# A change to a kernel

A Trainium2 kernel in raw Bass. Each change is traced through the code before it is run; then its result is given, and at the end why.

## The inputs

From the reference program:

~~~python
kernel_name = 'mk_flamingo_gated_d1_seqx_r8_882a5d'
~~~

The reference program's inputs, by name, type and shape:

~~~text
x: float32 [32, 128, 128]
ctx_768: float32 [32, 77, 96]
mask_BxS_bf1: bool [32, 128]
mask_BxS2_bf1: bool [32, 77]
g_xattn: float32 [1]
g_ffn: float32 [1]
L0_xattn_Wq: float32 [128, 128]
L0_xattn_Wk: float32 [96, 128]
L0_xattn_Wv: float32 [96, 128]
L0_xattn_W_film_in: float32 [128, 256]
L0_xattn_b_film_in: float32 [256]
L0_xattn_W_film_out: float32 [128, 256]
L0_xattn_b_film_out: float32 [256]
L0_xattn_g_norm_in: float32 [128]
L0_xattn_b_norm_in: float32 [128]
L0_xattn_g_norm_out: float32 [128]
L0_xattn_b_norm_out: float32 [128]
L0_xattn_g_ffn: float32 [128]
L0_xattn_b_ffn: float32 [128]
L0_xattn_W1: float32 [128, 512]
L0_xattn_b1: float32 [512]
L0_xattn_W2: float32 [512, 128]
L0_xattn_b2: float32 [128]
L0_xattn_log_dt: float32 [128]
L0_xattn_A_re: float32 [128, 64]
L0_xattn_A_im: float32 [128, 64]
L0_xattn_C_re: float32 [128, 64]
L0_xattn_C_im: float32 [128, 64]
L0_xattn_D_skip: float32 [128]
L0_xattn_mod_gate: float32 []
L0_ffn_router_w: float32 [8, 128]
L0_ffn_w1: float32 [8, 512, 128]
L0_ffn_b1: float32 [8, 512]
L0_ffn_w2: float32 [8, 128, 512]
L0_ffn_b2: float32 [8, 128]
~~~

## The kernel

This version passes the check below. Parts that the changes do not touch are left out, as marked.

~~~python
from contextlib import ExitStack
import concourse.bass as bass
from concourse import mybir
F32 = mybir.dt.float32
F16 = mybir.dt.float16
BF16 = mybir.dt.bfloat16
I32 = mybir.dt.int32
U32 = mybir.dt.uint32
U8 = mybir.dt.uint8
ALU = mybir.AluOpType
ACT = mybir.ActivationFunctionType
AX = mybir.AxisListType
B, T, D = 32, 128, 128
G, DV = 77, 96
H, DH = 4, 32
HID = 512
CH = HID // 128
E = 8
NS = 64
GROUP = 4
N = B // GROUP
GT = GROUP * T
GG = GROUP * G
ROUNDS = 4
EPS = 1e-5
SCALE = 1.0 / float(DH) ** 0.5
MASKED = -1e30
PICKED = -3e38
LO, HI = 8, 16
NL = LO + HI
ROUND = 12582912.0
TWO_PI = 6.2831845
INV_TWO_PI = 0.15915494309189535
W_UP = 64.0
X_UP = 4.0
H_UP = 16.0
def count(i, per, k):
    return i * per + k
def wait(eng, sem, i, per, k):
    v = count(i, per, k)
    if isinstance(v, int) and v <= 0:
        return
    eng.wait_ge(sem, v)
def build(nc, t, out):
    with ExitStack() as ctx:
        def sb(name, shape, dt=F32):
            return ctx.enter_context(nc.sbuf_tensor(name, shape, dt))
        def sem(name):
            return ctx.enter_context(nc.semaphore(name))
        X = sb("X", [128, B, D])
# ... lines 51 to 54 left out
        TOEP = sb("TOEP", [128, D * T])
        toep = TOEP[:, :].rearrange("s (d t) -> s d t", d=D)
        X3 = XIN[:, :, :].rearrange("p b d -> p (b d)").bitcast(F16).rearrange("p (k t) -> p k t", k=2)
        PS = ctx.enter_context(nc.psum_tensor("PS", [128, 8, 512], F32))
        Wq = sb("Wq", [D, D])
        Wk = sb("Wk", [DV, D])
        Wv = sb("Wv", [DV, D])
        WF = sb("WF", [D, 4 * D])
# ... lines 63 to 74 stand in the diff
        W1 = sb("W1", [D, HID])
        W2 = sb("W2", [128, CH, D])
        b1 = sb("b1", [128, CH])
        b2row = sb("b2row", [1, D])
        g_ffn = sb("g_ffn", [D, 1])
# ... lines 80 to 83 left out
        film_bias = E2b[:, 0:4, :].rearrange("p e d -> p (e d)")
# ... lines 85 to 91 left out
        def scratch(width):
            nonlocal taken
            taken += width
            assert taken <= B * D
            return Y[:, :, :].rearrange("p b d -> p (b d)")[:, taken - width:taken]
        ctx_T = sb("ctx_T", [DV, GG])
# ... lines 98 to 103 left out
        KT = sb("KT", [128, GG])
        V = sb("V", [G, GROUP, D])
        V_next = sb("V_next", [G, GROUP, D])
        bias_rows = sb("bias_rows", [128, GG], BF16)
        S = scratch(H * GROUP * G).rearrange("p (h j g) -> p h j g", h=H, j=GROUP)
        left = scratch(GROUP * G).rearrange("p (j g) -> p j g", j=GROUP)
        top = sb("top", [128, ROUNDS, GROUP, 8])
        neg_max = sb("neg_max", [128, H, GROUP])
        P = scratch(H * GROUP * G).rearrange("p (h j g) -> p h j g", h=H, j=GROUP)
        A = scratch(H * GROUP * G).rearrange("p (h j g) -> p h j g", h=H, j=GROUP)
        total = sb("total", [128, H, GROUP])
        share = sb("share", [128, H, GROUP])
# ... lines 116 to 118 left out
        kg = {}
        at = 0
        for name in ("are", "aim", "cre", "cim", "ldt", "dt", "re", "tu", "th", "s2", "c2", "t0", "t1", "t2",
                     "em", "q", "nr", "ni", "xr", "xi", "P", "Q"):
            kg[name] = TOEP[:, at:at + D]
            at += D
        for name, w in (("mag", NL), ("sa", NL), ("ta", NL), ("tb", LO), ("sb", LO), ("U", LO), ("u2", LO)):
            kg[name] = TOEP[:, at:at + D * w].rearrange("p (d l) -> p d l", l=w)
            at += D * w
        assert at <= D * T
        steps_i = sb("steps_i", [128, NL], I32)
        steps = sb("steps", [128, NL])
        quarter = sb("quarter", [128, 2])
        sign2 = sb("sign2", [128, 1])
        minus1 = sb("minus1", [128, D])
        kern = sb("kern", [128, 32 * HI])
        dskip = sb("dskip", [128, 32])
# ... lines 136 to 142 stand in the diff
            S_[name] = sem(name)
        st = type("Sems", (), S_)
        def sl(i):
            return bass.ds(i * GROUP, GROUP)
        def apart(eng, i):
            if not isinstance(i, int):
                nc.vector.memset(idle[:, :], 0.0)
        PER = dict(stats=GROUP, rstd=8, norm=GROUP, pool=7, tr=1, trev=1, bias=1, qkv=3, qkvev=3, scores=H,
                   S=H, neg=H, exp=H * GROUP, sel=H, sum=H,
                   share=2, weights=1, attnT=1, attnTev=1, cT=1, cTev=1, film=GROUP, fo=GROUP, xin=2 * GROUP)
        def mean_var(eng, src, mvt, signal):
            for j in range(GROUP):
                nc.vector.bn_stats(stats[:, j, :], src(j)).then_inc(st.bn_done, 1)
            for j in range(GROUP):
                eng.wait_ge(st.bn_done, j + 1)
                nc.vector.bn_aggr(mvt[:, j, :], stats[:, j, :]).then_inc(signal, 1)
            eng.sem_clear(st.bn_done)
        def stats_a(eng, i):
            wait(eng, st.x_loaded, i, 16, 16)
            wait(eng, st.norm_a, i, GROUP, 0)
            wait(eng, st.rstd_a, i, 8, 0)
            apart(eng, i)
            mean_var(eng, lambda j: X[:, bass.ds(i * GROUP + j, 1), :], mv, st.stats_a)
        def rstd_a(eng, i):
            wait(eng, st.stats_a, i, PER["stats"], GROUP)
# ... lines 168 to 172 left out
            def step(ins):
                nonlocal k
                k += 1
                ins.then_inc(st.rstd_a, 1)
            def last():
                wait(eng, st.rstd_a, i, 8, k)
            step(nc.gpsimd.tensor_tensor(ve, var, eps[:, :], ALU.add))
# ... lines 180 to 189 left out
            step(nc.gpsimd.tensor_tensor(vr, vr, eps[:, :], ALU.add))
            last()
            step(nc.gpsimd.tensor_tensor(r2, vr, mhalf[:, :], ALU.pow))
        def norm_a(eng, i):
            wait(eng, st.rstd_a, i, 8, 4)
            wait(eng, st.pool_a, i, PER["pool"], 0)
            wait(eng, st.tr_a, i, 1, 0)
            for j in range(GROUP):
                nc.scalar.activation(xl[:, j, :], X[:, bass.ds(i * GROUP + j, 1), :], ACT.Identity,
                                     bias=rs[:, 2, j:j + 1], scale=rs[:, 1, j:j + 1]).then_inc(st.norm_a, 1)
        def affine_a(eng, i):
            wait(eng, st.norm_a, i, GROUP, GROUP)
            wait(eng, st.rstd_a, i, 8, 8)
            nc.gpsimd.tensor_copy(XL[:, sl(i), :], xl[:, :, :]).then_inc(st.pool_a, 1)
# ... lines 204 to 207 left out
            nc.gpsimd.tensor_tensor(tmp[:, :, :], tmp[:, :, :], g_in[:, :].unsqueeze(1).to_broadcast([128, GROUP, D]),
                                    ALU.mult).then_inc(st.pool_a, 1)
            wait(eng, st.pool_a, i, PER["pool"], 2 + GROUP)
            nc.gpsimd.tensor_tensor(XIN[:, sl(i), :], tmp[:, :, :],
                                    b_in[:, :].unsqueeze(1).to_broadcast([128, GROUP, D]),
                                    ALU.add).then_inc(st.pool_a, 1)
        def bias_a(eng, i):
            wait(eng, st.scores, i, H, 0)
            nc.vector.tensor_scalar(bias_rows[0:97, :], ctx_mask[0:97, bass.ds(i * GG, GG)], -MASKED, MASKED,
                                    ALU.mult, ALU.add).then_inc(st.bias_ready, 1)
        def tr_a(eng, i):
            wait(eng, st.norm_a, i, GROUP, GROUP)
            wait(eng, st.fo, i - 2, GROUP, 0)
            wait(eng, st.xin, i - 2, PER["xin"], 0)
            wait(eng, st.qkvev, i, 3, 0)
            for j in range(GROUP):
                last = nc.tensor.transpose(PS[:, 0, j * T:(j + 1) * T], xl[:, j, :], ident[:, :])
            last.then_inc(st.tr_a, 1)
        def trev_a(eng, i):
            wait(eng, st.tr_a, i, 1, 1)
            wait(eng, st.qkv, i, 3, 0)
            nc.scalar.activation(xlT[:, :], PS[:, 0, :], ACT.Copy).then_inc(st.trev_a, 1)
        def qkv_a(eng, i):
            wait(eng, st.trev_a, i, 1, 1)
            wait(eng, st.ctx_loaded, i, 16, 16)
            nc.tensor.matmul(PS[:, 1, :], Wq[:, :], xlT[:, :], start=True, stop=True).then_inc(st.qkv, 1)
            nc.tensor.matmul(PS[:, 2, 0:GG], Wk[:, :], ctx_T[:, :], start=True, stop=True).then_inc(st.qkv, 1)
            for j in range(GROUP):
                last = nc.tensor.matmul(PS[0:G, 0, j * D:(j + 1) * D], ctx_T[:, j * G:(j + 1) * G], Wv[:, :],
                                        start=True, stop=True)
            last.then_inc(st.qkv, 1)
        def qkvev_a(eng, i):
            wait(eng, st.scores, i, H, 0)
            wait(eng, st.qkv, i, 3, 1)
            nc.scalar.activation(QT[:, :], PS[:, 1, :], ACT.Copy).then_inc(st.qkvev, 1)
            wait(eng, st.qkv, i, 3, 2)
            nc.scalar.activation(KT[:, :], PS[:, 2, 0:GG], ACT.Copy).then_inc(st.qkvev, 1)
        def vev_a(eng, i):
            wait(eng, st.qkv, i, 3, 3)
# ... lines 247 to 249 left out
        def v_a(eng, i):
            wait(eng, st.cT, i, 1, 0)
            wait(eng, st.qkvev, i, 3, 3)
            nc.gpsimd.tensor_tensor(V[:, :, :], V_next[:, :, :],
                                    ones[0:G, :].unsqueeze(1).to_broadcast([G, GROUP, D]), ALU.mult).then_inc(st.v_moved, 1)
        def scores_a(eng, i, h):
# ... lines 256 to 258 left out
            wait(eng, st.S_ready, i, H, h + 1 - H)
            r = slice(h * DH, (h + 1) * DH)
            o = slice(h * DH, h * DH + 1)
            nc.tensor.matmul(PS[:, 4 + h, 0:GG], ones_bf[o, :], bias_rows[o, :], start=True, stop=False)
# ... lines 263 to 266 left out
        def s_a(eng, i, h):
            wait(eng, st.scores, i, H, h + 1)
            wait(eng, st.sel_done, i, H, h + 1 - H)
            wait(eng, st.exp_done, i, PER["exp"], (h + 1) * GROUP - PER["exp"])
            nc.scalar.activation(S[:, h, :, :].rearrange("p j g -> p (j g)"), PS[:, 4 + h, 0:GG], ACT.Copy,
                                 scale=SCALE).then_inc(st.S_ready, 1)
        def topk_a(eng, i, h):
            wait(eng, st.S_ready, i, H, h + 1)
            apart(eng, i)
            for r in range(ROUNDS):
                for j in range(GROUP):
                    if r:
                        eng.wait_ge(st.repl_done, (r - 1) * GROUP + j + 1)
                    src = left[:, j, :] if r else S[:, h, j, :]
                    nc.vector.max(top[:, r, j, :], src).then_inc(st.max_done, 1)
                for j in range(GROUP):
                    eng.wait_ge(st.max_done, r * GROUP + j + 1)
                    src = left[:, j, :] if r else S[:, h, j, :]
                    nc.vector.match_replace(left[:, j, :], top[:, r, j, :], src, PICKED).then_inc(st.repl_done, 1)
# ... lines 286 to 294 left out
            wait(eng, st.sel_done, i, H, h + 1)
            nc.vector.tensor_reduce(total[:, h, :], p, AX.X, ALU.add).then_inc(st.sum_done, 1)
            eng.sem_clear(st.max_done)
            eng.sem_clear(st.repl_done)
        def exp_a(eng, i, h):
            wait(eng, st.neg_done, i, H, h + 1)
# ... lines 301 to 304 left out
        def share_a(eng, i):
            wait(eng, st.sum_done, i, H, H)
            wait(eng, st.weights, i, 1, 0)
            nc.vector.reciprocal(share[:, :, :], total[:, :, :]).then_inc(st.share_done, 1)
# ... lines 309 to 312 left out
        def weights_a(eng, i):
            wait(eng, st.share_done, i, 2, 2)
            wait(eng, st.attnT, i, 1, 0)
            nc.gpsimd.tensor_tensor(A[:, :, :, :].rearrange("p h j g -> p (h j) g"),
                                    P[:, :, :, :].rearrange("p h j g -> p (h j) g"),
                                    share[:, :, :].rearrange("p h j -> p (h j)").unsqueeze(2)
                                    .to_broadcast([128, H * GROUP, G]), ALU.mult).then_inc(st.weights, 1)
# ... lines 320 to 357 left out
        def xin_a(eng, i, js):
            wait(eng, st.pool_a, i, PER["pool"], 3 + GROUP)
            for j in js:
                wait(eng, st.fo, i, GROUP, j + 1)
                z = XIN[:, bass.ds(i * GROUP + j, 1), :]
                nc.vector.tensor_tensor(z, z, PS[:, bank_of[j], 0:D].unsqueeze(1), ALU.mult).then_inc(st.xin, 1)
                wait(eng, st.xin, i, PER["xin"], 2 * j + 1)
                nc.vector.tensor_tensor(z, z, PS[:, bank_of[j], D:2 * D].unsqueeze(1), ALU.add).then_inc(st.xin, 1)
# ... lines 366 to 426 left out
        def steps_of(eng, body, between=()):
# ... lines 428 to 455 left out
        def norm_factors(eng, i, mvt, rst, have, signal, used):
            wait(eng, have, i, GROUP, GROUP)
            wait(eng, used, i, GROUP, 0)
            nc.gpsimd.tensor_tensor(rst[:, 0, :], mvt[:, :, 1], eps[:, :], ALU.add).then_inc(signal, 1)
# ... lines 460 to 465 left out
        def normalise(eng, i, dst, src, rst, have, signal):
            wait(eng, have, i, 4, 4)
            for j in range(GROUP):
                nc.scalar.activation(dst(j), src(j), ACT.Identity, bias=rst[:, 2, j:j + 1],
                                     scale=rst[:, 1, j:j + 1]).then_inc(signal, 1)
        def row(arr, i, j):
            return arr[:, bass.ds(i * GROUP + j, 1), :]
        def xt_b(eng, i):
# ... lines 474 to 476 left out
            nc.vector.tensor_tensor(y, y, FO[:, sl(i), 0:D], ALU.mult).then_inc(st2.xt, 1)
            wait(eng, st2.xt, i, 3, 1)
            nc.vector.tensor_tensor(y, y, FO[:, sl(i), D:2 * D], ALU.add).then_inc(st2.xt, 1)
            wait(eng, st2.xt, i, 3, 2)
            nc.vector.tensor_tensor(y, y, XL[:, sl(i), :], ALU.add).then_inc(st2.xt, 1)
# ... lines 482 to 517 left out
        def xt2_b(eng, i):
# ... lines 519 to 521 left out
            nc.vector.tensor_tensor(y, y, PS[:, 5, :].rearrange("p (j d) -> p j d", j=GROUP),
                                    ALU.add).then_inc(st2.xt2, 1)
# ... lines 524 to 529 left out
        def xb_b(eng, i):
            nc.gpsimd.tensor_tensor(X[:, sl(i), :], X[:, sl(i), :],
                                    b_out[:, :].unsqueeze(1).to_broadcast([128, GROUP, D]), ALU.add).then_inc(st2.xb, 1)
        def x1_b(eng, i):
# ... lines 534 to 538 left out
            nc.vector.tensor_tensor(X[:, sl(i), :], X[:, sl(i), :], x2n[:, :, :], ALU.add).then_inc(st2.x1, 1)
# ... lines 540 to 551 left out
        def tr3ev_b(eng, i):
# ... lines 553 to 556 left out
            nc.scalar.activation(X3[:, 0, bass.ds(i * GT, GT)], PS[:, 6, :], ACT.Copy, scale=X_UP).then_inc(st2.x3high, 1)
        def keep_b(eng, i):
            wait(eng, st2.tr3ev, i, 1, 1)
            wait(eng, st2.x3high, i, 1, 1)
            nc.vector.scalar_tensor_tensor(out=X3[:, 1, bass.ds(i * GT, GT)], in0=x3T[:, :], scalar=X_UP,
                                           in1=X3[:, 0, bass.ds(i * GT, GT)], op0=ALU.mult,
                                           op1=ALU.subtract).then_inc(st2.x3keep, 1)
# ... lines 564 to 620 left out
        b2_ones = KT[0:33, 0:T // 2].bitcast(F16)
        gate = late(B * E).rearrange("p (b e) -> p b e", e=E)
        gw = sb("gw", [128, 6, B])
        gx = late(2 * B * E).rearrange("p (k b e) -> p k b e", k=2, e=E)
# ... lines 625 to 632 left out
        def gating_dve(eng):
            n = 0
            def link(ins):
                nonlocal n
                n += 1
                ins.then_inc(st3.gate_dve, 1)
                eng.wait_ge(st3.gate_dve, n)
# ... lines 640 to 646 left out
            link(nc.vector.tensor_copy(i8f[:, :, :], i8[:, :, 0:2]))
            link(nc.vector.tensor_tensor(gx[:, 0, :, :], logits[:, :, :], m8[:, :, 0:1].to_broadcast([128, B, E]),
                                         ALU.subtract))
            link(nc.vector.tensor_tensor(gw[:, 0, :], m8[:, :, 1], m8[:, :, 0], ALU.subtract))
            eng.wait_ge(st3.gate_act, 2)
            link(nc.vector.tensor_reduce(gw[:, 2, :], gx[:, 1, :, :], AX.X, ALU.add))
            link(nc.vector.scalar_tensor_tensor(out=gw[:, 3, :], in0=gw[:, 2, :], scalar=1e-9, in1=gw[:, 1, :],
                                                op0=ALU.mult, op1=ALU.add))
            link(nc.vector.tensor_scalar(gw[:, 3, :], gw[:, 3, :], 1.0, None, ALU.add))
            link(nc.vector.reciprocal(gw[:, 4, :], gw[:, 3, :]))
            link(nc.vector.tensor_scalar(gw[:, 4, :], gw[:, 4, :], gates[:, 1:2], 1.0 / (W_UP * H_UP), ALU.mult, ALU.mult))
            link(nc.vector.tensor_tensor(gw[:, 5, :], gw[:, 4, :], gw[:, 1, :], ALU.mult))
            ids = eid[:, :].unsqueeze(1).to_broadcast([128, B, E])
            for k in range(2):
                link(nc.vector.tensor_tensor(gx[:, k, :, :], ids, i8f[:, :, k:k + 1].to_broadcast([128, B, E]),
                                             ALU.is_equal))
                link(nc.vector.tensor_tensor(gx[:, k, :, :], gx[:, k, :, :],
                                             gw[:, 4 + k, :].unsqueeze(2).to_broadcast([128, B, E]), ALU.mult))
            link(nc.vector.tensor_tensor(gate[:, :, :], gx[:, 0, :, :], gx[:, 1, :, :], ALU.add))
        def gating_act(eng):
            eng.wait_ge(st3.gate_dve, 2 * B + 3)
            nc.scalar.activation(gx[:, 1, :, :], gx[:, 0, :, :], ACT.Exp).then_inc(st3.gate_act, 1)
            nc.scalar.activation(gw[:, 1, :], gw[:, 0, :], ACT.Exp).then_inc(st3.gate_act, 1)
        def eup_c(eng, i, e):
            for c in range(CH):
                wait(eng, st3.relu, i, CH * E, CH * (e - 1) + c + 1)
                w = [E1s[:, k, e, c * 128:(c + 1) * 128] for k in range(2)]
                x = [X3[:, k, bass.ds(i * GT, GT)] for k in range(2)]
# ... lines 675 to 677 left out
        def edown_c(eng, i, e):
# ... lines 679 to 681 left out
            for j in range(GROUP):
                o = PS[:, 4 + e % 2, j * D:(j + 1) * D]
                nc.tensor.matmul(o, b2_ones, b2s[:, e, :], start=True, stop=False)
                for c in range(CH):
                    h = [hids[:, e % 2, k, c, j * T:(j + 1) * T] for k in range(2)]
# ... lines 687 to 691 left out
        def hidden_act(eng, i, e):
            wait(eng, st3.low, i, 2 * E, 2 * (e - 1))
            wait(eng, st3.edown, i, E, e - 1)
            for half in range(2):
                for c in (2 * half, 2 * half + 1):
                    wait(eng, st3.eup, i, CH * E, CH * e + c + 1)
                    nc.scalar.activation(hid32[:, e % 2, c, :], PS[:, c, :], ACT.Relu, bias=E1b[:, e, c:c + 1],
                                         scale=H_UP / (W_UP * X_UP)).then_inc(st3.relu, 1)
                wait(eng, st3.relu, i, CH * E, CH * e + 2 * half + 2)
                s = slice(2 * half, 2 * half + 2)
                nc.scalar.activation(hids[:, e % 2, 0, s, :], hid32[:, e % 2, s, :], ACT.Copy).then_inc(st3.high, 1)
        def low_dve(eng, i, e):
            wait(eng, st3.edown, i, E, e - 1)
            for half in range(2):
                wait(eng, st3.high, i, 2 * E, 2 * e + half + 1)
                s = slice(2 * half, 2 * half + 2)
                nc.vector.tensor_tensor(hids[:, e % 2, 1, s, :], hid32[:, e % 2, s, :], hids[:, e % 2, 0, s, :],
                                        ALU.subtract).then_inc(st3.low, 1)
        def acc_dve(eng, i, e):
            wait(eng, st3.edown, i, E, e + 1)
            wait(eng, st3.eacc, i, GROUP * E, GROUP * e)
            for j in range(GROUP):
                x = X[:, bass.ds(i * GROUP + j, 1), :]
                nc.vector.scalar_tensor_tensor(out=x, in0=PS[:, 4 + e % 2, j * D:(j + 1) * D].unsqueeze(1),
                                               scalar=gate[:, bass.ds(i * GROUP + j, 1), e], in1=x,
                                               op0=ALU.mult, op1=ALU.add).then_inc(st3.eacc, 1)
# ... lines 718 to 727 left out
        def dve_c(eng, i, has_prev, has_next):
            for e in range(E):
                after = following(i, e, has_next)
                if after:
                    low_dve(eng, *after)
                acc_dve(eng, i, e)
# ... lines 734 to 739 stand in the diff
                body(eng, i, True, True)
            body(eng, N - 1, True, False)
        def split_act(eng, k):
            if k == 0:
                eng.wait_ge(st.loads_moe, 16 * 4)
                nc.scalar.activation(E1s[:, 0, :, :], E1, ACT.Copy, scale=W_UP).then_inc(st3.split_high, 1)
            else:
                eng.wait_ge(st3.split_low, 1)
                nc.scalar.activation(E2s_flat[:, 0, :, :], E2, ACT.Copy, scale=W_UP).then_inc(st3.split_high, 1)
        def split_dve(eng, k):
            src, dst = ((E1, E1s), (E2, E2s_flat))[k]
            if k == 0:
                eng.wait_ge(st.loads_moe, 16 * 4)
# ... lines 753 to 757 left out
                nc.vector.tensor_scalar(b2s[0:1, :, :], E2b[0:1, :, :], W_UP, None, ALU.mult).then_inc(st3.bias_prep, 1)
                nc.vector.scalar_tensor_tensor(out=b2s[32:33, :, :], in0=E2b[32:33, :, :], scalar=W_UP, in1=b2_high,
                                               op0=ALU.mult, op1=ALU.subtract).then_inc(st3.bias_prep, 1)
            eng.wait_ge(st3.split_high, k + 1)
            nc.vector.scalar_tensor_tensor(out=dst[:, 1, :, :], in0=src, scalar=W_UP, in1=dst[:, 0, :, :],
# ... lines 763 to 791 stand in the diff
            sp.wait_ge(st.kg_dve, KG_DVE)
            for q in range(4):
                sp.dma_start(bass.AP(tensor=kpad, offset=T - 1 + 32 * q * 2 * T, ap=[[HI, LO], [2 * T, 32], [1, HI]]),
                             kern[32 * q:32 * q + LO, :].rearrange("a (d b) -> a d b", b=HI)
                             ).then_inc(st.kpad_written, 16)
            sp.wait_ge(st.kpad_written, 16 * 5)
            for q in range(8):
                c = D // 8
                sp.dma_start(toep[:, q * c:(q + 1) * c, :],
                             bass.AP(tensor=kpad, offset=q * c * 2 * T, ap=[[1, T], [2 * T, c], [1, T]])
                             ).then_inc(st.toep_loaded, 16)
            with sp.Fori(3, N) as i:
                load(i)
            sp.wait_ge(st.conv, 8)
            sp.dma_start(E1, t["E1"]).then_inc(st.loads_moe, 16)
            sp.dma_start(E2, t["E2"]).then_inc(st.loads_moe, 16)
            for r in (0, 32):
                sp.dma_start(E2b[r:r + 1, :, :].rearrange("p e d -> p (e d)"), t["E2b"]).then_inc(st.loads_moe, 16)
            with sp.Fori(0, N) as i:
                wait(sp, st3.eacc, i, GROUP * E, GROUP * E)
                sp.dma_start(out[:, sl(i), :], X[:, sl(i), :]).then_inc(st3.stored, 16)
            sp.wait_ge(st3.stored, 16 * N)
        @block.gpsimd
        def _(pool):
            nc.gpsimd.memset(ident[:, :], 0.0).then_inc(st.consts, 1)
            nc.gpsimd.memset(ones[:, :], 1.0).then_inc(st.consts, 1)
            nc.gpsimd.memset(mhalf[:, :], -0.5).then_inc(st.consts, 1)
            nc.gpsimd.memset(zero[:, :], 0.0).then_inc(st.consts, 1)
            nc.gpsimd.memset(eps[:, :], EPS).then_inc(st.consts, 1)
            nc.gpsimd.memset(anti[:, :], 0.0).then_inc(st.consts, 1)
            nc.gpsimd.iota(steps_i[:, 0:LO], [[HI, LO]], base=0, channel_multiplier=0).then_inc(st.consts, 1)
            nc.gpsimd.iota(steps_i[:, LO:NL], [[1, HI]], base=0, channel_multiplier=0).then_inc(st.consts, 1)
            nc.gpsimd.iota(eid_i[:, :], [[1, E]], base=0, channel_multiplier=0).then_inc(st.consts, 1)
            pool.wait_ge(st.consts, 9)
            nc.gpsimd.affine_select(out=ident[:, :], in_=ident[:, :], compare_op=ALU.not_equal, fill=1.0, base=0,
                                    pattern=[[-1, 128]], channel_multiplier=1).then_inc(st.consts, 1)
            nc.gpsimd.affine_select(out=anti[:, :], in_=anti[:, :], compare_op=ALU.not_equal, fill=1.0, base=-127,
                                    pattern=[[1, 128]], channel_multiplier=1).then_inc(st.consts, 1)
            nc.gpsimd.tensor_copy(steps[:, :], steps_i[:, :]).then_inc(st.consts, 1)
            nc.gpsimd.tensor_copy(eid[:, :], eid_i[:, :]).then_inc(st.consts, 1)
# ... lines 832 to 838 stand in the diff
            pool.wait_ge(st2.prep_pool, 4)
            steps_of(pool, pool_b)
# ... lines 841 to 853 stand in the diff
            act.dma_start(b2row[:, :], t["b2"]).then_inc(st.loads_mlp, 16)
            act.dma_start(g_ffn[:, :], t["g_ffn"]).then_inc(st.loads_mlp, 16)
# ... lines 856 to 886 stand in the diff
                act.wait_ge(st.rev, g + 1)
                nc.scalar.activation(XIN[:, g * GROUP:(g + 1) * GROUP, :], PS[:, g, :].rearrange(
                    "p (j d) -> p j d", j=GROUP), ACT.Copy).then_inc(st.rev_act, 1)
            for q in range(0, 8, 2):
                act.wait_ge(st.conv, q + 1)
                nc.scalar.activation(Y[:, :, 16 * q:16 * q + 16], PS[:, q, :].rearrange("p (d b) -> p b d", b=B),
                                     ACT.Copy).then_inc(st.y_ready, 1)
            n1_b(act, 0)
            tr1ev_b(act, 0)
            steps_of(act, act_b, (lambda: split_act(act, 0), lambda: split_act(act, 1)))
# ... lines 897 to 903 stand in the diff
            steps_c(act, act_c)
        @block.vector
        def _(dve):
            nc.vector.memset(ctx_mask[:, :], 0).then_inc(st.masks_clear, 1)
            nc.vector.memset(dskip[:, :], 0.0).then_inc(st.masks_clear, 1)
            nc.vector.memset(ones_bf[:, :], 1.0).then_inc(st.masks, 1)
            nc.vector.memset(minus1[:, :], -1.0).then_inc(st.masks, 1)
            for p, first, second, two in ((0, 0.25, 0.0, 2.0), (64, 0.0, 0.25, -2.0)):
# ... lines 912 to 919 stand in the diff
            nc.vector.memset(film_row[:, 0, :], 0.0).then_inc(st.film_params, 1)
            nc.vector.memset(part_ones[:, :], 1.0).then_inc(st.film_params, 1)
            for r in (0, 32):
                b = film_bias[r:r + 1, :]
                nc.vector.tensor_scalar(b, b, mod[r:r + 1, :], None, ALU.mult).then_inc(st.film_params, 1)
            dve.wait_ge(st.film_params, 5)
            for r in (0, 32):
                for k in range(2):
                    b = film_bias[r:r + 1, 2 * k * D:(2 * k + 1) * D]
                    nc.vector.tensor_scalar(b, b, 1.0, None, ALU.add).then_inc(st.film_params, 1)
            dve.wait_ge(st.film_params, 9)
            for r in (0, 32):
                nc.vector.tensor_copy(film_row[r:r + 1, r // 32, :], film_bias[r:r + 1, :]).then_inc(st.film_params, 1)
# ... lines 933 to 976 stand in the diff
            tt("t0", "em", "t0", ALU.mult)
            tt("nr", "t0", "q", ALU.subtract)
            tt("t1", "s2", "c2", ALU.mult)
            ts("t0", "em", 1.0, ALU.add, 2.0, ALU.mult)
            tt("ni", "t0", "t1", ALU.mult)
            tt("t0", "cre", "nr", ALU.mult)
            tt("t1", "cim", "ni", ALU.mult)
            tt("xr", "t0", "t1", ALU.subtract)
# ... lines 985 to 994 stand in the diff
            tt("t0", "t0", "t2", ALU.mult)
            link(nc.vector.tensor_scalar(kg["P"], kg["t0"], sign2[:, :], None, ALU.mult))
            tt("t0", "xi", "are", ALU.mult)
            tt("t1", "xr", "aim", ALU.mult)
# ... lines 999 to 1004 stand in the diff
                                         ALU.mult))
            link(nc.vector.tensor_tensor(kg["u2"], kg["sb"], kg["Q"].unsqueeze(2).to_broadcast([128, D, LO]), ALU.mult))
            link(nc.vector.tensor_tensor(kg["U"], kg["U"], kg["u2"], ALU.add))
# ... lines 1008 to 1013 stand in the diff
                dve.wait_ge(st.kg_dve, 4)
                k0 = kern[:, :].rearrange("a (d b) -> a d b", b=HI)[:, :, 0]
                for q in range(4):
                    o = slice(32 * q, 32 * q + LO)
                    nc.vector.tensor_tensor(k0[o, :], k0[o, :], dskip[o, :], ALU.add).then_inc(st.kg_dve, 1)
# ... lines 1019 to 1021 left out
            nc.vector.tensor_scalar(g_out[:, :], g_out[:, :], gates[:, 0:1], None, ALU.mult).then_inc(st2.prep_pool, 1)
            nc.vector.tensor_scalar(b_out[:, :], b_out[:, :], gates[:, 0:1], None, ALU.mult).then_inc(st2.prep_pool, 1)
# ... lines 1024 to 1031 left out
            dve.wait_ge(st2.prep_pe, 1)
            nc.vector.tensor_tensor(b1p[:, :], b1[:, :], PS[:, 7, 0:CH], ALU.add).then_inc(st2.prep_pool, 1)
            nc.vector.memset(zero[:, 0:1], 0.0).then_inc(st2.prep_pool, 1)
            xt_b(dve, 0)
            steps_of(dve, dve_b, (lambda: split_dve(dve, 0), lambda: split_dve(dve, 1)))
            x1_b(dve, N - 1)
# ... lines 1038 to 1052 stand in the diff
            pe.wait_ge(st.kg_chain, KG_CHAIN)
            for d in range(D):
                q, r = d // 32, d % 32
                last = nc.tensor.matmul(PS[32 * q:32 * q + LO, 3, r * HI:(r + 1) * HI], kg["U"][:, d, :],
                                        kg["sa"][:, d, LO:NL], start=True, stop=True, skip_group_check=True)
            last.then_inc(st.kg_mm, 1)
            pe.wait_ge(st.film_params, 12)
            steps_of(pe, pe_a, (lambda: pe.wait_ge(st.kg_dve, 4),))
# ... lines 1061 to 1066 left out
            pe.wait_ge(st.S_ready, N * H)
# ... lines 1068 to 1070 left out
            pe.wait_ge(st.rev_act, N // 2)
            pe.wait_ge(st.rev_dve, N // 2)
            for d in range(D):
                q, r = d // 16, d % 16
                last = nc.tensor.matmul(PS[:, q, r * B:(r + 1) * B], toep[:, d, :], XIN[:, :, d], start=True, stop=True)
# ... lines 1076 to 1082 stand in the diff
            tr1_b(pe, 0)
            pe.wait_ge(st2.prep_pool, 4)
            pe.wait_ge(st2.prep_act, 1)
            steps_of(pe, pe_b)
            tr3_b(pe, N - 1)
# ... lines 1088 to 1094 left out
def kernel(**inputs):
    import numpy as np
    import concourse.bacc as bacc
    from concourse.bass_utils import run_bass_kernel_spmd
    a = {k: np.asarray(v) for k, v in inputs.items()}
    p = "L0_xattn_"
    row = lambda v: v.reshape(1, -1)
    data = {
        "x": a["x"].transpose(1, 0, 2),
        "ctx": a["ctx_768"].transpose(2, 0, 1).reshape(DV, B * G),
# ... lines 1105 to 1120 stand in the diff
        "E2": a["L0_ffn_w2"].reshape(E, D, CH, 128).transpose(3, 0, 2, 1).reshape(128, E, HID),
        "E2b": row(a["L0_ffn_b2"]),
    }
    nc = bacc.Bacc("TRN2", target_bir_lowering=False, num_devices=1)
    arrays, t = {}, {}
    for name, v in data.items():
        v = np.ascontiguousarray(v)
        arrays[f"in_{name}"] = v
        t[name] = nc.dram_tensor(f"in_{name}", v.shape, mybir.dt.from_np(v.dtype), kind="ExternalInput").ap()
    out = nc.dram_tensor("out", (T, B, D), F32, kind="ExternalOutput").ap()
    build(nc, t, out)
    r = run_bass_kernel_spmd(nc, [arrays], core_ids=[0])
    return np.ascontiguousarray(r.results[0]["out"].transpose(1, 0, 2))
~~~

## The check

Each version is built for the chip and then run in the instruction-level simulator with its race detector on. The run must end, and the outputs must be finite and agree with the reference within bounds. A version can fail by a data race, a semaphore race, a deadlock, NaN or inf, wrong values, a read of memory that it has not written, or a refusal by the build. The simulator fills memory that was never written with NaN and refuses most reads of bytes that still belong to an earlier tile. The race detector takes semaphore waits and drains, with what follows from them, as order. Queue order serves between TensorE's matmuls and transposes, except in the row-tile case below; on another engine it does not order a compute instruction's write after an earlier compute instruction's read, whatever the distance. It also counts as data races, when nothing orders them, two engines on one PSUM bank and 32-partition quadrant, reads included; two matmuls from different row tiles of one tiling mode into one bank and quadrant; and two Pool instructions in which different Q7 cores both read or both write the same 16 partitions, the cores being counted from each operand's start partition. A wait on an engine's compute instruction covers its earlier compute instructions. Most reads of SBUF or PSUM bytes last written under another tensor's name are refused, padding included.

## Change 1, to the kernel above

~~~diff
--- before.py
+++ after.py
@@ -63,12 +63,10 @@
         film_row = sb("film_row", [33, 2, 4 * D], F16)
         part_ones = sb("part_ones", [33, T], F16)
         ones_bf = sb("ones_bf", [128, T], BF16)
-        mod = sb("mod", [128, 1])
-        g_in = sb("g_in", [128, D])
-        b_in = sb("b_in", [128, D])
-        g_out = sb("g_out", [128, D])
-        b_out = sb("b_out", [128, D])
-        gates = sb("gates", [128, 2])
+        row_params = sb("row_params", [128, 4 * D + 3])
+        g_in, b_in, g_out, b_out = (row_params[:, k * D:(k + 1) * D] for k in range(4))
+        mod = row_params[:, 4 * D:4 * D + 1]
+        gates = row_params[:, 4 * D + 1:4 * D + 3]
         text_mask = sb("text_mask", [128, B], U8)
         text_w = sb("text_w", [128, B])
         ctx_mask = sb("ctx_mask", [128, B * G], U8)
@@ -136,7 +134,7 @@
         zero = sb("zero", [128, 128])
         kpad = nc.dram_tensor("kpad", [D, 2 * T], F32, kind="Internal")
         S_ = {}
-        for name in """loads_first loads_kernel loads_mlp loads_moe x_loaded ctx_loaded bn_done consts kg_chain kg_dve kg_act
+        for name in """loads_first loads_kernel loads_skip kg_mag loads_mlp loads_moe x_loaded ctx_loaded bn_done consts kg_chain kg_dve kg_act
             kg_mm kpad_written toep_loaded masks masks_clear v_moved rev rev_act rev_dve film_params stats_a rstd_a norm_a pool_a tr_a trev_a bias_ready qkv
             qkvev scores S_ready max_done repl_done neg_done exp_done sel_done sum_done share_done weights attnT
             attnTev cT cTev film fo xin conv y_ready""".split():
@@ -734,6 +732,8 @@
         def act_c(eng, i, has_prev, has_next):
             for e in range(E):
                 hidden_act(eng, i, e)
+                if isinstance(i, int) and i == 0 and e == 0:
+                    gating_act(eng)
         def steps_c(eng, body):
             body(eng, 0, False, True)
             with eng.Fori(1, N - 1) as i:
@@ -763,29 +763,26 @@
                                            op0=ALU.mult, op1=ALU.subtract).then_inc(st3.split_low, 1)
         kpad_ap = kpad.ap()
         KG_DVE = 8
-        KG_CHAIN = 54
+        KG_CHAIN = 53
         block = ctx.enter_context(nc.Block())
         @block.sync
         def _(sp):
+            def load(i):
+                wait(sp, st.x_loaded, i, 16, 0)
+                sp.dma_start(X[:, sl(i), :], t["x"][:, sl(i), :]).then_inc(st.x_loaded, 16)
+                wait(sp, st.qkv, i, 3, 0)
+                sp.dma_start(ctx_T[:, :], t["ctx"][:, bass.ds(i * GG, GG)]).then_inc(st.ctx_loaded, 16)
+            load(0)
             for src, dst in ((t["Wq"], Wq[:, :]), (t["Wk"], Wk[:, :]), (t["Wv"], Wv[:, :])):
                 sp.dma_start(dst, src).then_inc(st.loads_first, 16)
             sp.wait_ge(st.masks_clear, 1)
             for h in range(H):
                 sp.dma_start(ctx_mask[h * DH:h * DH + 1, :], t["ctx_mask"]).then_inc(st.loads_first, 16)
             sp.dma_start(text_mask[:, :], t["text_mask"]).then_inc(st.loads_first, 16)
-            for dst, src in ((g_in, t["g_in"]), (b_in, t["b_in"]), (mod, t["mod"])):
-                sp.dma_start(dst[:, :], src.to_broadcast([128, src.shape[1]])).then_inc(st.loads_first, 16)
-            for k, name in enumerate(("WFi", "WFo")):
-                sp.dma_start(WF[:, k * 256:(k + 1) * 256], t[name]).then_inc(st.loads_first, 16)
-            for k, name in enumerate(("bFi", "bFo")):
-                for r in (0, 32):
-                    sp.dma_start(film_bias[r:r + 1, k * 256:(k + 1) * 256], t[name]).then_inc(st.loads_first, 16)
-            def load(i):
-                wait(sp, st.x_loaded, i, 16, 0)
-                sp.dma_start(X[:, sl(i), :], t["x"][:, sl(i), :]).then_inc(st.x_loaded, 16)
-                wait(sp, st.qkv, i, 3, 0)
-                sp.dma_start(ctx_T[:, :], t["ctx"][:, bass.ds(i * GG, GG)]).then_inc(st.ctx_loaded, 16)
-            for i in range(3):
+            sp.dma_start(WF[:, :], t["WF"]).then_inc(st.loads_first, 16)
+            for r in (0, 32):
+                sp.dma_start(film_bias[r:r + 1, :], t["bF"]).then_inc(st.loads_first, 16)
+            for i in (1, 2):
                 load(i)
             sp.wait_ge(st.consts, 9)
             sp.dma_start(kpad_ap[:, 0:T - 1], zero[:, 0:T - 1]).then_inc(st.kpad_written, 16)
@@ -832,7 +829,7 @@
             pool.wait_ge(st.consts, 13)
             pool.wait_ge(st.masks, 8)
             rstd_a(pool, 0)
-            pool.wait_ge(st.loads_first, 16 * 17)
+            pool.wait_ge(st.loads_first, 16 * 12)
             affine_a(pool, 0)
             steps_of(pool, pool_a)
             norm_factors(pool, 0, mv1, rs1, st2.s1, st2.r1, st2.n1)
@@ -841,13 +838,14 @@
             norm_factors(pool, N - 1, mv3, rs3, st2.s3, st2.r3, st2.n3)
         @block.scalar
         def _(act):
-            for dst, src in ((kg["are"], "are"), (kg["aim"], "aim"), (kg["cre"], "cre"), (kg["cim"], "cim")):
-                for half in range(2):
-                    act.dma_start(dst[half * NS:(half + 1) * NS, :], t[src]).then_inc(st.loads_kernel, 16)
+            act.dma_start(TOEP[:, 0:4 * D], t["AC"]).then_inc(st.loads_kernel, 16)
             act.dma_start(kg["ldt"], t["ldt"].to_broadcast([128, D])).then_inc(st.loads_kernel, 16)
+            act.dma_start(row_params[:, :], t["row_params"].to_broadcast([128, 4 * D + 3])).then_inc(st.loads_first, 16)
             act.wait_ge(st.masks_clear, 2)
             for q in range(4):
-                act.dma_start(dskip[32 * q:32 * q + 1, :], t["dskip"][:, 32 * q:32 * q + 32]).then_inc(st.loads_kernel, 16)
+                act.dma_start(dskip[32 * q:32 * q + 1, :], t["dskip"][:, 32 * q:32 * q + 32]).then_inc(st.loads_skip, 16)
+            act.wait_ge(st.loads_kernel, 16 * 2)
+            nc.scalar.activation(kg["dt"], kg["ldt"], ACT.Exp).then_inc(st.kg_act, 1)
             act.dma_start(W1[:, :], t["W1"]).then_inc(st.loads_mlp, 16)
             act.dma_start(W2[:, :, :], t["W2"]).then_inc(st.loads_mlp, 16)
             act.dma_start(b1[:, :], t["b1"]).then_inc(st.loads_mlp, 16)
@@ -856,31 +854,24 @@
             act.dma_start(b_ffn[:, :], t["b_ffn"]).then_inc(st.loads_mlp, 16)
             act.dma_start(RW[:, :], t["RW"]).then_inc(st.loads_mlp, 16)
             act.dma_start(E1b[:, :, :], t["E1b"]).then_inc(st.loads_mlp, 16)
-            for k, (dst, src) in enumerate(((g_out[:, :], "g_out"), (b_out[:, :], "b_out"), (gates[:, 0:1], "gx"),
-                                            (gates[:, 1:2], "gf"))):
-                act.dma_start(dst, t[src].to_broadcast([128, t[src].shape[1]])).then_inc(st.loads_mlp, 16)
-            act.wait_ge(st.loads_kernel, 16 * 13)
-            nc.scalar.activation(kg["dt"], kg["ldt"], ACT.Exp).then_inc(st.kg_act, 1)
+            act.wait_ge(st.kg_chain, 1)
+            nc.scalar.activation(kg["th"], kg["re"], ACT.Tanh, scale=0.5).then_inc(st.kg_act, 1)
+            for k, l in enumerate([HI * a for a in range(LO)] + list(range(HI))):
+                nc.scalar.activation(kg["mag"][:, :, k], kg["re"], ACT.Exp, scale=float(l)).then_inc(st.kg_mag, 1)
+            act.wait_ge(st.kg_chain, 16)
+            for name in ("s2", "c2", "sa", "sb"):
+                nc.scalar.activation(kg[name], kg[name], ACT.Sin, scale=TWO_PI).then_inc(st.kg_act, 1)
             norm_a(act, 0)
             trev_a(act, 0)
             qkvev_a(act, 0)
             vev_a(act, 0)
-            act.wait_ge(st.kg_chain, 1)
-            nc.scalar.activation(kg["th"], kg["re"], ACT.Tanh, scale=0.5).then_inc(st.kg_act, 1)
-            act.wait_ge(st.kg_chain, 10)
-            nc.scalar.activation(kg["mag"], kg["mag"], ACT.Exp).then_inc(st.kg_act, 1)
-            act.wait_ge(st.kg_chain, 17)
-            nc.scalar.activation(kg["s2"], kg["s2"], ACT.Sin, scale=TWO_PI).then_inc(st.kg_act, 1)
-            nc.scalar.activation(kg["c2"], kg["c2"], ACT.Sin, scale=TWO_PI).then_inc(st.kg_act, 1)
-            nc.scalar.activation(kg["sa"], kg["sa"], ACT.Sin, scale=TWO_PI).then_inc(st.kg_act, 1)
-            nc.scalar.activation(kg["sb"], kg["sb"], ACT.Sin, scale=TWO_PI).then_inc(st.kg_act, 1)
             for h in range(3):
                 s_a(act, 0, h)
             steps_of(act, act_a)
             attnTev_a(act, N - 1)
             cTev_a(act, N - 1)
             fo_a(act, N - 1, range(GROUP))
-            act.wait_ge(st.loads_mlp, 16 * 12)
+            act.wait_ge(st.loads_mlp, 16 * 8)
             nc.scalar.activation(W1g[:, :], W1[:, :], ACT.Copy, scale=g_ffn[:, :]).then_inc(st2.prep_act, 1)
             nc.scalar.activation(gates[:, :], gates[:, :], ACT.Tanh).then_inc(st2.prep_act, 1)
             for g in range(0, N, 2):
@@ -897,7 +888,6 @@
             n2_b(act, N - 1)
             n3_b(act, N - 1)
             tr3ev_b(act, N - 1)
-            gating_act(act)
             act.wait_ge(st3.split_low, 2)
             act.wait_ge(st2.xt, 3 * N)
             act.wait_ge(st3.bias_prep, 1)
@@ -912,8 +902,40 @@
                 nc.vector.memset(quarter[p:p + 64, 0:1], first).then_inc(st.masks, 1)
                 nc.vector.memset(quarter[p:p + 64, 1:2], second).then_inc(st.masks, 1)
                 nc.vector.memset(sign2[p:p + 64, :], two).then_inc(st.masks, 1)
+            n = 0
+            def link(ins):
+                nonlocal n
+                n += 1
+                ins.then_inc(st.kg_chain, 1)
+                dve.wait_ge(st.kg_chain, n)
+            def tt(o, a, b, op):
+                link(nc.vector.tensor_tensor(kg[o], kg[a], kg[b], op))
+            def ts(o, a, s1, op1, s2=None, op2=ALU.bypass):
+                link(nc.vector.tensor_scalar(kg[o], kg[a], s1, s2, op1, op2))
+            dve.wait_ge(st.consts, 13)
+            dve.wait_ge(st.loads_kernel, 16 * 2)
+            dve.wait_ge(st.kg_act, 1)
+            tt("re", "are", "dt", ALU.mult)
+            tt("t0", "aim", "dt", ALU.mult)
+            ts("tu", "t0", INV_TWO_PI, ALU.mult)
+            ts("t0", "tu", 0.5, ALU.mult)
+            ts("t1", "t0", ROUND, ALU.add, -ROUND, ALU.add)
+            tt("s2", "t0", "t1", ALU.subtract)
+            ts("t0", "t0", 0.25, ALU.add)
+            ts("t1", "t0", ROUND, ALU.add, -ROUND, ALU.add)
+            tt("c2", "t0", "t1", ALU.subtract)
+            assert n == 9
+            stp = steps[:, :].unsqueeze(1).to_broadcast([128, D, NL])
+            link(nc.vector.tensor_tensor(kg["sa"], kg["tu"].unsqueeze(2).to_broadcast([128, D, NL]), stp, ALU.mult))
+            link(nc.vector.tensor_scalar(kg["tb"], kg["sa"][:, :, 0:LO], quarter[:, 1:2], None, ALU.add))
+            link(nc.vector.tensor_scalar(kg["sa"], kg["sa"], quarter[:, 0:1], None, ALU.add))
+            link(nc.vector.tensor_scalar(kg["ta"], kg["sa"], ROUND, -ROUND, ALU.add, ALU.add))
+            link(nc.vector.tensor_tensor(kg["sa"], kg["sa"], kg["ta"], ALU.subtract))
+            link(nc.vector.tensor_scalar(kg["sb"], kg["tb"], ROUND, -ROUND, ALU.add, ALU.add))
+            link(nc.vector.tensor_tensor(kg["sb"], kg["tb"], kg["sb"], ALU.subtract))
+            assert n == 16
             stats_a(dve, 0)
-            dve.wait_ge(st.loads_first, 16 * 17)
+            dve.wait_ge(st.loads_first, 16 * 12)
             nc.vector.tensor_scalar(text_w[:, :], text_mask[:, :], 1.0 / H, None, ALU.mult).then_inc(st.masks, 1)
             bias_a(dve, 0)
             nc.vector.tensor_scalar(WF[:, :], WF[:, :], mod[:, :], None, ALU.mult).then_inc(st.film_params, 1)
@@ -933,44 +955,16 @@
             dve.wait_ge(st.film_params, 11)
             nc.vector.tensor_tensor(film_row[32:33, 0, :], film_bias[32:33, :], film_row[32:33, 1, :],
                                     ALU.subtract).then_inc(st.film_params, 1)
-            n = 0
-            def link(ins):
-                nonlocal n
-                n += 1
-                ins.then_inc(st.kg_chain, 1)
-                dve.wait_ge(st.kg_chain, n)
-            def tt(o, a, b, op):
-                link(nc.vector.tensor_tensor(kg[o], kg[a], kg[b], op))
-            def ts(o, a, s1, op1, s2=None, op2=ALU.bypass):
-                link(nc.vector.tensor_scalar(kg[o], kg[a], s1, s2, op1, op2))
-            dve.wait_ge(st.consts, 13)
-            dve.wait_ge(st.loads_kernel, 16 * 13)
-            dve.wait_ge(st.kg_act, 1)
-            tt("re", "are", "dt", ALU.mult)
-            tt("t0", "aim", "dt", ALU.mult)
-            ts("tu", "t0", INV_TWO_PI, ALU.mult)
-            ts("t0", "tu", 0.5, ALU.mult)
-            ts("t1", "t0", ROUND, ALU.add, -ROUND, ALU.add)
-            tt("s2", "t0", "t1", ALU.subtract)
-            ts("t0", "t0", 0.25, ALU.add)
-            ts("t1", "t0", ROUND, ALU.add, -ROUND, ALU.add)
-            tt("c2", "t0", "t1", ALU.subtract)
-            assert n == 9
-            stp = steps[:, :].unsqueeze(1).to_broadcast([128, D, NL])
-            link(nc.vector.tensor_tensor(kg["mag"], kg["re"].unsqueeze(2).to_broadcast([128, D, NL]), stp, ALU.mult))
-            link(nc.vector.tensor_tensor(kg["sa"], kg["tu"].unsqueeze(2).to_broadcast([128, D, NL]), stp, ALU.mult))
-            link(nc.vector.tensor_scalar(kg["tb"], kg["sa"][:, :, 0:LO], quarter[:, 1:2], None, ALU.add))
-            link(nc.vector.tensor_scalar(kg["sa"], kg["sa"], quarter[:, 0:1], None, ALU.add))
-            link(nc.vector.tensor_scalar(kg["ta"], kg["sa"], ROUND, -ROUND, ALU.add, ALU.add))
-            link(nc.vector.tensor_tensor(kg["sa"], kg["sa"], kg["ta"], ALU.subtract))
-            link(nc.vector.tensor_scalar(kg["sb"], kg["tb"], ROUND, -ROUND, ALU.add, ALU.add))
-            link(nc.vector.tensor_tensor(kg["sb"], kg["tb"], kg["sb"], ALU.subtract))
-            assert n == 17
-            dve.wait_ge(st.kg_act, 7)
+            tt("t0", "are", "are", ALU.mult)
+            tt("t1", "aim", "aim", ALU.mult)
+            tt("t0", "t0", "t1", ALU.add)
+            link(nc.vector.reciprocal(kg["t2"], kg["t0"]))
+            dve.wait_ge(st.kg_act, 2)
             ts("t0", "th", -1.0, ALU.mult, 1.0, ALU.add)
             link(nc.vector.reciprocal(kg["t0"], kg["t0"]))
             tt("em", "th", "t0", ALU.mult)
             ts("em", "em", 2.0, ALU.mult)
+            dve.wait_ge(st.kg_act, 6)
             tt("q", "s2", "s2", ALU.mult)
             ts("q", "q", 2.0, ALU.mult)
             ts("t0", "q", -1.0, ALU.mult, 1.0, ALU.add)
@@ -985,10 +979,6 @@
             tt("t0", "cre", "ni", ALU.mult)
             tt("t1", "cim", "nr", ALU.mult)
             tt("xi", "t0", "t1", ALU.add)
-            tt("t0", "are", "are", ALU.mult)
-            tt("t1", "aim", "aim", ALU.mult)
-            tt("t0", "t0", "t1", ALU.add)
-            link(nc.vector.reciprocal(kg["t2"], kg["t0"]))
             tt("t0", "xr", "are", ALU.mult)
             tt("t1", "xi", "aim", ALU.mult)
             tt("t0", "t0", "t1", ALU.add)
@@ -999,6 +989,7 @@
             tt("t0", "t0", "t1", ALU.subtract)
             tt("t0", "t0", "t2", ALU.mult)
             ts("Q", "t0", -2.0, ALU.mult)
+            dve.wait_ge(st.kg_mag, NL)
             link(nc.vector.tensor_tensor(kg["sa"], kg["sa"], kg["mag"], ALU.mult))
             link(nc.vector.tensor_tensor(kg["sb"], kg["sb"], kg["mag"][:, :, 0:LO], ALU.mult))
             link(nc.vector.tensor_tensor(kg["U"], kg["sa"][:, :, 0:LO], kg["P"].unsqueeze(2).to_broadcast([128, D, LO]),
@@ -1008,6 +999,7 @@
             assert n == KG_CHAIN, n
             def kernel_out():
                 dve.wait_ge(st.kg_mm, 1)
+                dve.wait_ge(st.loads_skip, 16 * 4)
                 for q in range(4):
                     o = slice(32 * q, 32 * q + LO)
                     nc.vector.tensor_copy(kern[o, :], PS[o, 3, :]).then_inc(st.kg_dve, 1)
@@ -1038,15 +1030,15 @@
             logit_b(dve, N - 1)
             keep_b(dve, N - 1)
             dve.wait_ge(st2.logit, N)
+            low_dve(dve, 0, 0)
             gating_dve(dve)
-            low_dve(dve, 0, 0)
             steps_c(dve, dve_c)
         @block.tensor
         def _(pe):
             pe.wait_ge(st.consts, 11)
-            pe.wait_ge(st.loads_first, 16 * 17)
+            tr_a(pe, 0)
+            pe.wait_ge(st.loads_first, 16 * 12)
             pe.wait_ge(st.masks, 1)
-            tr_a(pe, 0)
             qkv_a(pe, 0)
             for h in range(H):
                 scores_a(pe, 0, h)
@@ -1076,7 +1068,7 @@
                 if r == 15:
                     last.then_inc(st.conv, 1)
             pe.wait_ge(st.y_ready, 8)
-            pe.wait_ge(st.loads_mlp, 16 * 12)
+            pe.wait_ge(st.loads_mlp, 16 * 8)
             for c in range(CH):
                 last = nc.tensor.matmul(PS[:, 7, c:c + 1], W1[:, c * 128:(c + 1) * 128], b_ffn[:, :], start=True, stop=True)
             last.then_inc(st2.prep_pe, 1)
@@ -1105,16 +1097,17 @@
         "text_mask": a["mask_BxS_bf1"].view(np.uint8).T,
         "ctx_mask": a["mask_BxS2_bf1"].view(np.uint8).reshape(1, B * G),
         "Wq": a[p + "Wq"], "Wk": a[p + "Wk"], "Wv": a[p + "Wv"],
-        "WFi": a[p + "W_film_in"], "WFo": a[p + "W_film_out"],
-        "bFi": row(a[p + "b_film_in"]), "bFo": row(a[p + "b_film_out"]),
-        "g_in": row(a[p + "g_norm_in"]), "b_in": row(a[p + "b_norm_in"]), "mod": a[p + "mod_gate"].reshape(1, 1),
-        "g_out": row(a[p + "g_norm_out"]), "b_out": row(a[p + "b_norm_out"]),
-        "gx": a["g_xattn"].reshape(1, 1), "gf": a["g_ffn"].reshape(1, 1),
+        "WF": np.concatenate([a[p + "W_film_in"], a[p + "W_film_out"]], axis=1),
+        "bF": row(np.concatenate([a[p + "b_film_in"], a[p + "b_film_out"]])),
+        "row_params": row(np.concatenate([a[p + "g_norm_in"], a[p + "b_norm_in"], a[p + "g_norm_out"],
+                                          a[p + "b_norm_out"], a[p + "mod_gate"].reshape(1),
+                                          a["g_xattn"].reshape(1), a["g_ffn"].reshape(1)])),
         "g_ffn": a[p + "g_ffn"].reshape(D, 1), "b_ffn": a[p + "b_ffn"].reshape(D, 1),
         "W1": a[p + "W1"], "b1": a[p + "b1"].reshape(CH, 128).T,
         "W2": a[p + "W2"].reshape(CH, 128, D).transpose(1, 0, 2), "b2": row(a[p + "b2"]),
-        "ldt": row(a[p + "log_dt"]), "are": a[p + "A_re"].T, "aim": a[p + "A_im"].T, "cre": a[p + "C_re"].T,
-        "cim": a[p + "C_im"].T, "dskip": row(a[p + "D_skip"]),
+        "ldt": row(a[p + "log_dt"]),
+        "AC": np.concatenate(2 * [np.concatenate([a[p + n].T for n in ("A_re", "A_im", "C_re", "C_im")], axis=1)]),
+        "dskip": row(a[p + "D_skip"]),
         "RW": a["L0_ffn_router_w"].T,
         "E1": a["L0_ffn_w1"].transpose(2, 0, 1),
         "E1b": a["L0_ffn_b1"].reshape(E, CH, 128).transpose(2, 0, 1),
~~~

### Trace

1. Hunks in order.
 - Names: `mod`, `g_in`, `b_in`, `g_out`, `b_out`, `gates` become views of `row_params` [128, 515].
 - Semaphores `loads_skip` and `kg_mag` are added.
 - `act_c` calls `gating_act` after `hidden_act(0, 0)`.
 - `KG_CHAIN` 54 to 53.
 - SP: `load(0)` goes first; `WF` and `bF` are merged.
 - Pool: `loads_first` 17 to 12.
 - ACT: one `AC` DMA, `row_params`, `dskip` on `loads_skip`, early `dt`; 24 Exp into `mag`; Tanh and Sin before `norm_a(0)`; `loads_mlp` 12 to 8; old `gating_act` removed.
 - DVE: the first 16 links precede `stats_a`; the `t2` links move up; waits are split; `low_dve(0, 0)` precedes `gating_dve`.
 - PE: `tr_a` precedes the `loads_first` wait; `loads_mlp` 8.
 - Host arrays are concatenated to match.

2. DMA counts. `loads_first`: three weights, four `ctx_mask`, `text_mask`, `WF`, two `bF` make 11 on SP; `row_params` on ACT makes 12. All printed waits ask 16*12, the full total, so no partial mix of completions satisfies one. `loads_kernel`: `AC` and `ldt` make 2, matching 16*2. `loads_skip`: 4, matching 16*4. `loads_mlp`: W1, W2, b1, b2row, g_ffn, b_ffn, RW, E1b make 8, matching 16*8.

3. Shapes. `A_re.T` is [64, 128]; four side by side give [64, 512], twice gives [128, 512]. The `kg` loop places are, aim, cre, cim at 0, 128, 256, 384, so `TOEP[:, 0:4 * D]` is exactly these, with `ldt` next at 512. `row_params` is 4*128+3 = 515 in both tensor and host row, in the order g_in, b_in, g_out, b_out, mod, gx, gf, which agrees with the view offsets 512 and 513:515. `WF` is 512 wide, `film_bias` 4*128. All scalars are fp32 at 4-byte offsets, so aligned.

4. Who loads each view before its first read? `mod` and `g_in`: DVE and Pool wait for 12 loads. `gates`: ACT applies Tanh after `loads_mlp` only, with no direct wait for `loads_first`. However, ACT's `s_a(act, 0, h)` waits on `scores`, issued by PE after `pe.wait_ge(st.loads_first, 16 * 12)`. That order carries over. `g_out` is scaled by DVE, which waited itself. In-place Tanh and scaling touch bytes disjoint from `g_in`, `b_in` and `mod`.

5. Chain count. Links 1 to 9 end at `c2`; then sa, tb, sa, ta, sa, sb, sb make 16, and the assert holds. Only the `mag` multiply was dropped, so 54-1 = 53 with reordering neutral. The definitions of `n`, `link`, `tt` and `ts` move along with the first use.

6. Does DVE read its own memsets unordered now that the chain is early? `quarter` is written before link 1, and link 11 reads it after the waits on `kg_chain` 1 to 10, which cover earlier DVE instructions. `sign2` is read later still. `steps` comes through consts 13. The page on VectorE in the Trainium skill says the drain alone does not protect such a read; here a semaphore wait stands between.

7. ACT values of `kg_act`: dt 1, th 2, s2 3, c2 4, sa 5, sb 6. DVE waits 2 before reading `th` and 6 before reading `s2`. Of the `kg` views, DVE writes `t0`, `t1`, `t2`, `em` between link 16 and that wait; ACT at that time touches only `re`, `th`, `mag`, `s2`, `c2`, `sa`, `sb`. No overlap. `kg["re"]` is never rewritten. Is `t2` clobbered before its use at `tt("t0", "t0", "t2", ...)`? The printed links between write t0, em, q, nr, t1, ni, xr, xi, P only. It survives.

8. `mag`: for k = 0 the scale is 0, giving 1; k = 7 gives 112; k = 8 gives 0; k = 23 gives 15. The two iotas hold 0..112 by 16, then 0..15: same order. 24 increments meet `dve.wait_ge(st.kg_mag, NL)`. An ACT output with step 24 is a plain free-dimension step. Later the toep DMA overwrites these bytes after `kg_dve` 8, which follows DVE's waits on `kg_mag` and `kg_act`, so ACT's reads are finished.

9. Startup cycle? DVE waits for consts 13, loads_kernel and `kg_act` 1; ACT needs only `masks_clear` 2 and DMAs for these. ACT waits chain 1 and 16, which DVE reaches without stats. Then `norm_a(0)` needs Pool's rstd, which needs `masks` 8 (two memsets plus six, before the chain) and `stats_a`, after link 16. PE `tr_a(0)` needs norm_a. SP's `load(1)` waits qkv 3, after every first load has been issued. No cycle.

10. `tr_a(pe, 0)` before the load wait reads only `xl` and `ident`; consts 11 covers the affine_select and norm_a 4 covers xl. Bank 0 has no earlier user. `qkv_a` still follows the loads wait.

11. `dskip` moved to `loads_skip`. Its memset precedes the DMA by `masks_clear` 2. The only printed reader is `kernel_out`, now after `dve.wait_ge(st.loads_skip, 16 * 4)`.

12. Gating. ACT runs `hidden_act(0, 0)`: its waits on low and edown are for values at most 0 and are skipped; it needs eup 1 to 4. High rises to 2, releasing `low_dve(0, 0)`. DVE then does 2*32+3 = 67 links and ACT's `gating_act` waits 67; then gate_act 2 releases DVE. ACT's e = 1 work follows, and DVE's accumulations follow `gate`. In the Fori trips `i` is no int and at i = 7 the test is false, so gating_act runs once. Does PE's first eup wait on gating? Its prefix (lines 1088 to 1094) and lines 675 to 677 are left out; the printed lines show no such wait.

13. Lost order: formerly ACT's first writes to `hid32` and `hids` followed 67 gating links. Now they follow eup, whose operand `X3[:, 1]` comes from `keep_b`. What remains is whether hid32/hids share bytes with gating's `logits`, `m8` or `gx`; apart from that of `gx`, those allocations are left out. `gate` itself must live beside hids through every expert, and `gx` comes from the same `late` allocator. Nothing printed shows an overlap.

14. Left-out lines 1019 to 1021 may hold a wait by DVE before scaling `g_out`; they are not judged.

15. Weighing: every count, shape and wait in print agrees, and no fault was found. The riskiest new access is ACT's early write of `hids` beside gating; next is Tanh on `gates`, closed by PE's `loads_first` wait. The forecast is a pass, with remaining doubt on the unseen gating buffers.

Verdict before the run: it passes the check (chance of passing: 82 in 100).

### Result

The version passed the check.

## Why change 1 passed

A near version deadlocked:

~~~text
DeadlockException: Deadlock detected!
simulate(): machine quiescent with 33 timeline(s) still parked — deadlock:
  core 0 I-1666: parked on SemWait { wait: SyncWait { sync_type: semaphore, id: 101, ant_name: Some("loads_kernel"), wait_mode: sem_ge_imm, wait_value: Some(208), wait_reg: None }, receive_overhead_ns: 11 }
  core 0 I-167: parked on SemWait { wait: SyncWait { sync_type: semaphore, id: 123, ant_name: Some("stats_a"), wait_mode: sem_ge_imm, wait_value: Some(4), wait_reg: None }, receive_overhead_ns: 35 }
[cut]
~~~

From that version to this one:

~~~diff
--- before.py
+++ after.py
@@ -914,5 +914,5 @@
                 link(nc.vector.tensor_scalar(kg[o], kg[a], s1, s2, op1, op2))
             dve.wait_ge(st.consts, 13)
-            dve.wait_ge(st.loads_kernel, 16 * 13)
+            dve.wait_ge(st.loads_kernel, 16 * 2)
             dve.wait_ge(st.kg_act, 1)
             tt("re", "are", "dt", ALU.mult)
~~~

The deciding rule comes from the code: every wait must ask for a value that the increments left in the program can reach. The change cuts `loads_kernel` to two DMAs, `AC` and `ldt`: the eight half loads become the one `AC` load, and the four `dskip` loads move to `loads_skip`. Its ceiling is 16*2 = 32. ACT and DVE both wait on it, and DVE's line must read `dve.wait_ge(st.loads_kernel, 16 * 2)`.

In the near version that one line kept 16 * 13 = 208. The message shows I-1666 parked on `loads_kernel` with wait value 208. The differing line is the only printed wait on `loads_kernel` that asks for 208, so this is DVE's wait. I-167, parked on `stats_a` for 4, is likely Pool's `rstd_a(pool, 0)`: the change puts `stats_a(dve, 0)` after the first 16 links, so a stuck DVE never produces statistics. The passing kernel before the change had 13 increments (eight halves, `ldt`, four `dskip`), so 208 was reachable there.

The other renumbered totals also agree: `loads_first` 11 on SP plus `row_params` is 12, `loads_mlp` 8, `loads_skip` 4, `kg_mag` 24, and `kg_chain` recounts to 53. By the same arithmetic the near version's semaphore could not reach 208 on a chip either; not run there.

The trace in hindsight. Step 2 decided it: it recounted the DMAs on each merged semaphore and found `loads_kernel` at two, matching 16*2, the very wait that the near version got wrong. Step 9 then traced the startup order that the stuck wait breaks, from DVE through `stats_a` to Pool. Step 5 took the remaining links as unchanged; a full recount gives 53.

Steps 12, 13 and 14 rested partly on left-out lines: PE's prefix, the `late` allocations and the lines before the `g_out` scaling. The pass settles, for the simulator, the doubt whether `hids` or `hid32` overlaps gating's buffers harmfully, and whether PE's first expert matmul waits on gating. The allocations themselves stay unseen.

To carry over. When DMAs are merged or moved to another semaphore, recount the increments left on each one and compare every wait on it, on every engine, with that total.
